# A change to a kernel

A Trainium2 kernel in raw Bass. Each change is traced through the code before it is run; then its result is given, and at the end why.

## The inputs

From the reference program:

~~~python
kernel_name = 'mk_gnn_resnorm_d4_gnn_r8_260f5a'
~~~

The reference program's inputs, by name, type and shape:

~~~text
x: float32 [1250, 512]
src: int32 [21250]
dst: int32 [21250]
edge_attr_4: float32 [21250, 4]
edge_attr_8: float32 [21250, 8]
L0_gnn_W_gat: float32 [512, 512]
L0_gnn_att_src: float32 [8, 64]
L0_gnn_att_dst: float32 [8, 64]
L0_gnn_gat_bias: float32 [512]
L0_gnn_bn_gamma: float32 [512]
L0_gnn_bn_beta: float32 [512]
L0_gnn_W_skip: float32 [512, 512]
L0_gnn_b_skip: float32 [512]
L1_gnn_W_up0: float32 [128, 128]
L1_gnn_W_up1: float32 [128, 128]
L1_gnn_W_mlp1: float32 [8, 64]
L1_gnn_W_mlp2: float32 [64, 64]
L1_gnn_W_mlp3: float32 [64, 64]
L1_gnn_W_mlp4: float32 [64, 512]
L1_gnn_W_out0: float32 [256, 128]
L1_gnn_W_out1: float32 [256, 128]
L2_gnn_W: float32 [512, 512]
L2_gnn_a: float32 [1024, 1]
L2_gnn_base_w: float32 [512, 512]
L2_gnn_spline_w: float32 [512, 512, 8]
L3_gnn_w: float32 [512, 1024]
~~~

## The kernel

This version passes the check below. Parts that the changes do not touch are left out, as marked.

~~~python
import numpy as np
import concourse.bass as bass
from concourse import mybir
from contextlib import ExitStack
N, D, E = 1250, 512, 21250
H, C = 8, 64
MUL, HID = 128, 64
NP, NB = 125, 10
KT = D // 128
EC = E // NP
GT = 4
GS = GT * 128
# ... lines 13 to 15 left out
R_DL, R_SRCF, R_SRCI, R_Y, R_F = 0, 1, 2, 4, 8
NEG = -1.0e30
# ... lines 18 to 50 left out
HB = NB // 2
# ... lines 52 to 55 left out
        self.eng, self.sem, self.n, self.i, self.per, self.at = eng, sem, 0, None, 0, 0
# ... lines 57 to 69 left out
        self.i, self.per, self.at = i, per, 0
# ... lines 71 to 73 left out
        self.i, self.at = None, 0
def build(nc, a, out):
# ... lines 76 to 83 left out
    with ctx:
# ... lines 85 to 88 left out
        def sem(name):
            return ctx.enter_context(nc.semaphore(name))
# ... lines 91 to 110 left out
        sel_r = sb("sel_r", [128, 2 * H])
# ... lines 112 to 115 left out
        ident = sb("ident", [128, 128])
        upper = sb("upper", [128, 128])
        ones = sb("ones", [128, 192])
# ... lines 119 to 122 left out
        epsc = sb("epsc", [128, 1])
# ... lines 124 to 136 left out
        def at(off, shape, dt=f32):
            size = int(np.prod(shape[1:]))
            words = size if dt in (f32, f32r, i32, u32) else (size + 1) // 2
            assert off + words <= ARENA
            v = arena[:shape[0], off:off + words]
            if dt != f32:
                v = v.bitcast(dt)
            if len(shape) == 3:
                v = v.rearrange("p (a b) -> p a b", a=shape[1])
            if len(shape) == 4:
                v = v.rearrange("p (a b c) -> p a b c", a=shape[1], b=shape[2])
            return v
        PS = ctx.enter_context(nc.psum_tensor("PS", [128, 8, 512], f32))
# ... lines 150 to 159 left out
        EMP = NT // 4
# ... lines 161 to 180 left out
        sc = sb("sc", [NP, NB, 2 * H])
# ... lines 182 to 184 left out
        uv = sb("uv", [NP, NB, 2 * H])
# ... lines 186 to 237 left out
        w_up0, w_up1 = at(25504, [128, MUL]), at(25632, [128, MUL])
        w_m4 = at(25952, [128, 4 * MUL])
        w_o0, w_o1 = at(26464, [128, 2, MUL]), at(26720, [128, 2, MUL])
        msgT = at(10240, [128, 8, NDB * DB])
        gidx = sb("gidx", [128, 2, TP], u32)
# ... lines 243 to 256 stand in the diff
        rden2 = at(21700, [128, N])
        Psum = at(25500, [NP, N])
        w_sp = at(12500, [128, 2, KT * D])
        basis_at = [at(o, [128, KT * HB * NP]) for o in (27000, 5000)]
# ... lines 261 to 291 left out
        s_cols_cp = sem("s_cols_cp")
# ... lines 293 to 325 left out
        s_l2_agg = sem("s_l2_agg")
        s_l2_cp = sem("s_l2_cp")
# ... lines 328 to 332 left out
        s_mt_cp = sem("s_mt_cp")
# ... lines 334 to 349 left out
        s_r4_ps = sem("s_r4_ps")
        s_psum_ok = sem("s_psum_ok")
# ... lines 352 to 367 left out
        s_skip_ps = sem("s_skip_ps")
        s_sort_ok = sem("s_sort_ok")
        s_lane_ok = sem("s_lane_ok")
        s_lane_cp = sem("s_lane_cp")
# ... lines 372 to 378 stand in the diff
        s_t_ok = sem("s_t_ok")
        s_tot_ok = sem("s_tot_ok")
        s_tpw_ps = sem("s_tpw_ps")
        s_uv2_in = sem("s_uv2_in")
# ... lines 383 to 398 left out
        s_r4_cp = sem("s_r4_cp")
# ... lines 400 to 410 left out
        s_y1_cp = sem("s_y1_cp")
# ... lines 412 to 453 left out
        mm_no = {key: k + 1 for k, key in enumerate(products_in_order())}
        silu_no = {key: k + 1 for k, key in enumerate(silus_in_order())}
        def hid3_of(m):
            return hid3_end if m >= NM - 2 else hid3
        def hid2(n):
            return hid2_of[n // 2 % 2][:, n % 2, :]
        def kview(w):
            return w.rearrange("(k p) n -> p k n", p=128)
# ... lines 462 to 467 stand in the diff
        def _(sp):
            sp.dma_start(dsti, a["dst"].rearrange("(p e) -> p e", p=NP)).then_inc(s_dst_in, 16)
            sp.dma_start(srci, a["src"].rearrange("(p e) -> p e", p=NP)).then_inc(s_rec_in, 16)
            sp.dma_start(a4, a["edge_attr_4"].rearrange("(p e) k -> p e k", p=NP)).then_inc(s_rec_in, 16)
# ... lines 472 to 474 left out
            for q, name in enumerate(("L0_gnn_att_src", "L0_gnn_att_dst")):
# ... lines 476 to 480 left out
            flat = recs.rearrange("(q p e) k -> q p (e k)", p=128, e=EMP)
            for q in range(NQ):
                sp.dma_start(flat[q], empty.rearrange("p e k -> p (e k)")).then_inc(s_recs_clear, 16)
# ... lines 484 to 491 left out
            for q, name in enumerate(("L0_gnn_gat_bias", "L0_gnn_bn_gamma", "L0_gnn_bn_beta")):
# ... lines 493 to 497 left out
            def load_row(h):
                sp.dma_start(as_b[:, h % 2, :], as_rows[h:h + 1, :].to_broadcast([NP, N])).then_inc(s_asb_in0, 16)
# ... lines 500 to 513 left out
            for q in range(2):
                sp.dma_start(UV[:, 1, q, :], uv_rows[1 + q * H:2 + q * H, :].to_broadcast([NP, N])).then_inc(s_uv_in1, 16)
            with sp.Fori(0, H // 2 - 1) as i:
                for par in range(2):
                    sp.wait_ge(s_uv_free, i * 2 + (par + 3))
                    for q in range(2):
                        sp.dma_start(UV[:, par, q, :], uv_rows[bass.ds(i * 2 + (par + 2 + q * H), 1), :].to_broadcast([NP, N]))\
# ... lines 521 to 556 left out
            sp.wait_ge(s_psum_ok, NB)
# ... lines 558 to 583 left out
        def _(pool):
            pool.memset(upper[:], 1.0)
            pool.memset(ident[:], 0.0)
            pool.memset(ones[:], 1.0)
            pool.memset(epsc[:], EPS)
# ... lines 589 to 594 left out
            pool.memset(wa2[:], 0.0)
# ... lines 596 to 609 left out
            pool.affine_select(out=ident[:], in_=ident[:], compare_op=ALU.not_equal, fill=1.0, base=0,
# ... lines 611 to 620 left out
            for h in range(HROWS + 2, H):
                pool.wait_ge(s_asb_free, h + 1)
                pool.nop(nofuse=True)
                pool.dma_start(as_b[:, h % 2, :], as_rows[h:h + 1, :].to_broadcast([NP, N]))\
# ... lines 625 to 656 left out
            pool.dma_start(rrow[0:C, :], rec_rows[H - 2:H - 1, :].to_broadcast([C, N])).then_inc(s_den_io, 16)
# ... lines 658 to 690 left out
        def _(pe):
# ... lines 692 to 699 left out
            t.matmul(PS[:, 1, 64:64 + NDB], ones[:NP, 0:128], tot_e[:], start=True, stop=True).then_inc(s_order_ps, 1)
            def count_order():
                pe.wait_ge(s_tot_ok, 2)
                t.matmul(PS[:NP, 0, 0:NBK], upper[:NP, :NP], tot, start=True, stop=True)
                t.matmul(PS[:, 0, 32:32 + NBK], ones[:NP, 0:128], tot, start=True, stop=True).then_inc(s_order_ps, 1)
# ... lines 705 to 727 left out
            def quad_rows(w, xt, q, bank, done):
                n0, n1 = q * 512, min(N, (q + 1) * 512)
                for k in range(KT):
                    ins = t.matmul(PS[32 * k:32 * k + 32, bank, 0:n1 - n0], w[:, k, :], xt[:, k, n0:n1], start=True, stop=True,
                                   tile_position=(0, 32 * k))
                ins.then_inc(done, 1)
            def row_part(q):
                if q == 2:
                    pe.wait_ge(s_r4_cp, 2)
                pe.wait_ge(s_r4_cp, q + 1)
                n0, n1 = q * 512, min(N, (q + 1) * 512)
                t.matmul(PS[:2 * H, 2 + q % 2, 0:n1 - n0], sel_r[:NP], rows4[:, n0:n1], start=True, stop=True).then_inc(s_rows_ps, 1)
# ... lines 740 to 767 left out
            t.matmul(PS[:NBK, 3, 8:9], gbase[0:1, :], ones[0:1, 0:1], start=True, stop=True).then_inc(s_gc_ps, 1)
            for j in range(ROUNDS):
# ... lines 770 to 777 left out
                if j == ROUNDS - 3:
                    pe.wait_ge(s_r4_cp, 1)
                    quad_rows(wa, xT, 2, 2, s_r4_ps)
                if j == ROUNDS - 2:
                    pe.wait_ge(s_r4_cp, 3)
# ... lines 783 to 817 left out
            for n in range(NPAIR):
# ... lines 819 to 825 left out
                if n == SKIP0:
                    pe.wait_ge(s_cols_cp, 1)
                if n >= SKIP0 and (n - SKIP0) % 2 == 0 and (n - SKIP0) // 2 < NB * (KT + 1):
                    skip_part((n - SKIP0) // 2 // (KT + 1), (n - SKIP0) // 2 % (KT + 1) - 1)
            def max_rows(h):
                if h >= 2:
                    pe.wait_ge(s_asb_free, h + 1)
                for q in range(3):
                    n0, n1 = q * 512, min(N, (q + 1) * 512)
# ... lines 835 to 916 left out
            pe.wait_ge(s_uv2_in, 6)
            pe.wait_ge(s_hid_ok, silu_no[3, NM - 1])
            uv_transposes(uv, 2 * H, s_uvt_ps, 5)
            pe.wait_ge(s_uvrow_ok, 1)
            pe.wait_ge(s_hs1_ok, 1)
            def den_columns():
                pe.wait_ge(s_head_free, H + 2)
                for b in range(NB):
                    ins = t.matmul(PS[:NP, 7, b:b + 1], drow[C:C + 1, b * NP:(b + 1) * NP], ones[C:C + 1, 0:1],
                                   start=True, stop=True, tile_position=(C, 0))
                ins.then_inc(s_den_ps, 1)
            def rec_rows():
                pe.wait_ge(s_rrow_ok, H // 2 + 1)
                for b in range(NB):
                    ins = t.matmul(PS[C:2 * C, b // 4, (b % 4) * NP:(b % 4 + 1) * NP],
                                   rcol[:, 1, b:b + 1].to_broadcast([NP, C]), ident[:NP, :NP], start=True, stop=True,
                                   tile_position=(0, C))
                ins.then_inc(s_den_ps, 1)
            def products_of_head(i, par):
                pe.wait_ge(s_hs_ok, i * 2 + (par + 1))
                pe.wait_ge(s_head_free, i * 2 + (par + 1))
                for sblk in range(NB):
                    pe.wait_ge(s_p_ok, i * (2 * NB) + (par * NB + sblk + 1))
                    for q in range(3):
                        n0, n1 = q * 512, min(N, (q + 1) * 512)
                        ins = t.matmul(PS[:, 3 * par + q, 0:n1 - n0], hs[:, sblk, par * C:par * C + 2 * C],
                                       wt[:, sblk % WR, n0:n1], start=(sblk == 0), stop=(sblk == NB - 1))
# ... lines 944 to 949 left out
            def back(b):
# ... lines 951 to 954 left out
                for k in range(KT):
                    ins = t.transpose(PS[:NP, 6 + b % 2, k * 128:(k + 1) * 128], OT[:, k, b * NP:(b + 1) * NP], ident[:])
                ins.then_inc(s_o_ps, 1)
            def x1_transposes(b):
# ... lines 959 to 961 left out
                for k in range(4):
                    src = x_sb[:, b, 0:MUL] if k == 0 else x_sb[:, b, MUL + k - 1:D:3]
                    ins = t.transpose(PS[:, 4 + b % 2, k * 128:k * 128 + NP], src, ident[:NP, :NP])
# ... lines 965 to 975 left out
            def w2_transposed(c):
                if c >= 1:
                    pe.wait_ge(s_wa_cp, KT + c + 1)
                for k in range(KT):
                    ins = t.transpose(PS[:, c % 2, k * 128:(k + 1) * 128], w_l2[:, k, c * 128:(c + 1) * 128], ident[:])
                ins.then_inc(s_wt_ps, 1)
            pe.wait_ge(s_gelu_ok, 1)
            for b in range(NB + 3):
                if b == 5:
                    pe.wait_ge(s_wl2_in, 32)
                    t.transpose(PS[:, 1, 0:2 * KT], a2r[:], ident[:2 * KT, :2 * KT]).then_inc(s_wt_ps, 1)
# ... lines 987 to 1002 left out
            def tpw(k, buf, n):
                pe.wait_ge(s_prod_ok, n + TP - 2)
                for q in range(2):
                    r = slice(q * HID, (q + 1) * HID)
                    t.matmul(PS[:, tpw_bank[(2 * k + q) % 4], :], h3[r, buf, k * 128:(k + 1) * 128], w_m4[r, :], start=True, stop=True,
                             tile_position=(q * HID, 0)).then_inc(s_tpw_ps, 1)
            def scat(m, n):
                pe.wait_ge(s_prod_ok, n + (TP + 1))
                pe.wait_ge(s_sel_ok, n + (2 * TP + 1))
                s, bank = m % 4, out_bank[m % 4]
                for v, quad, c0, c1, o0, start, stop in (
# ... lines 1014 to 1017 left out
                    w = (c1 - c0) * MUL
                    ins = t.matmul(PS[quad * DB:(quad + 1) * DB, bank, o0 * MUL:o0 * MUL + w], sel4[:, s, v * DB:(v + 1) * DB],
                                   prod[:, s, c0 * MUL:c1 * MUL], start=start, stop=stop, tile_position=(0, quad * DB))
# ... lines 1021 to 1039 left out
            def x2_transposes(b):
# ... lines 1041 to 1043 left out
                for k in range(KT):
                    ins = t.transpose(PS[:, 6 + b % 2, k * 128:k * 128 + NP], x_sb[:, b, k * 128:(k + 1) * 128], ident[:NP, :NP])
                ins.then_inc(s_xt_ps, 1)
            def msg_transposes(b):
                for h in range(2):
                    if b >= 2:
                        pe.wait_ge(s_mt_cp, 2 * (b - 2) + h + 1)
                    for k in range(4):
                        c0 = (4 * b + k) * 256 + h * 128
                        ins = t.transpose(PS[:, 2 * (b % 2) + h, k * 128:(k + 1) * 128], acc[:, c0:c0 + 128], ident[:])
                    ins.then_inc(s_mt_ps, 1)
            msg_transposes(0)
            for b in range(NB):
                if b + 1 < NB:
                    msg_transposes(b + 1)
                pe.wait_ge(s_mt_cp, 2 * (b + 1))
                if b == 0:
                    pe.wait_ge(s_wo_ok, 1)
                if b >= 2:
                    pe.wait_ge(s_y1_cp, b - 1)
                for q, pair in enumerate(((0, 7), (2, 4), (6, 1), (3, 5))):
                    for n, (c, w) in enumerate(zip(pair, (w_o0, w_o0) if q == 0 else (w_o1, w_o1))):
                        ins = t.matmul(PS[:NP, 4 + b % 2, q * MUL:(q + 1) * MUL], msgT[:, c, b * NP:(b + 1) * NP], w[:, n, :],
                                       start=(n == 0), stop=(n == 1))
# ... lines 1068 to 1130 stand in the diff
                                w[:, k * D:(k + 1) * D], start=(first and k == 0), stop=False, skip_group_check=True)
            def spline_step(half, i, par):
                slot = 1 - par
                pe.wait_ge(s_wsp_in0 if slot == 0 else s_wsp_in1, i * 16 + 16 * (4 * half + 1))
                pe.wait_ge(s_basis_ok, i * 2 + (NSPL * half + par + 1))
# ... lines 1136 to 1156 left out
            for i in range(NSPL // 2):
                for par in range(2):
                    spline_step(1, i, par)
                    if 2 * i + par == NSPL - 2:
                        pe.wait_ge(s_big_ok, 1)
                        t.matmul(PS[:NP, 0, 0:NB], upper[:NP, :NP], big[:], start=True, stop=True)
                        t.matmul(PS[:NP, 0, 16:16 + NB], ones[:NP, 0:NP], big[:], start=True, stop=True).then_inc(s_big_ps, 1)
            def x3_transposes(b):
# ... lines 1165 to 1167 left out
                for k in range(KT):
                    ins = t.transpose(PS[:, 1 + b % 2, k * 128:k * 128 + NP], x_sb[:, b, k * 128:(k + 1) * 128], ident[:NP, :NP])
# ... lines 1170 to 1173 left out
            for q in range(2):
                ins = t.matmul(PS[:, 0, 32 + q:33 + q], blist[:, q, :], ones[:NP, 0:1],
# ... lines 1176 to 1225 left out
        def _(act):
# ... lines 1227 to 1229 left out
            def ln_sqrt(layer, b):
                act.wait_ge(s_ln_var, (layer - 1) * NB + b + 1)
                A(rstd[:, b:b + 1], mv[:, b, 1:2], ACT.Sqrt, bias=epsc[:NP, :]).then_inc(s_ln_sd, 1)
            def evac_T(dst, done, copied, banks, n0, layer, then):
                if layer:
                    ln_sqrt(layer, 0)
                for b in range(NB):
                    if layer and b + 1 < NB:
                        ln_sqrt(layer, b + 1)
                    act.wait_ge(done, n0 + b + 1)
                    A(dst[:, :, b * NP:(b + 1) * NP],
                      PS[:, banks[b % 2], :].rearrange("p (k n) -> p k n", k=KT)[:, :, 0:NP], ACT.Copy).then_inc(copied, 1)
# ... lines 1242 to 1245 left out
            def evac_uv(dst, nr, b0, ok, done):
                act.wait_ge(done, 1)
                for q in range(3):
                    n0, n1 = q * 4 * NP, min(N, (q + 1) * 4 * NP)
                    ins = A(dst[:, n0:n1], PS[:nr, b0 + q, 0:n1 - n0], ACT.Copy)
                ins.then_inc(ok, 1)
            def scale_lanes(j):
# ... lines 1253 to 1255 left out
                for n in range(SB):
                    r, e, c = (j % SBUFS) * PR + n // 2, n % 2, j * SB + n
                    ins = A(lane_dl[:, r, :, e], lane_oh[:, r, :, e], ACT.Copy, scale=dl1[:, c:c + 1])
                ins.then_inc(s_lane_cp, 1)
            def gat_out(b):
                act.wait_ge(s_h_ps, b + 1)
                A(h_sb[:, b, :], PS[:NP, 6 + b % 2, :], ACT.Copy).then_inc(s_h_cp, 1)
            def w_transposed(c):
                act.wait_ge(s_wt_ps, c + 1)
                A(wgT[:, c, :], PS[:, 2 + c % 2, :], ACT.Copy).then_inc(s_wa_cp, 1)
            for b in range(NB):
                act.wait_ge(s_xt_ps, b + 1)
                A(xT[:, :, b * NP:(b + 1) * NP],
                  PS[:, 4 + b % 2, :].rearrange("p (k n) -> p k n", k=KT)[:, :, 0:NP], ACT.Copy).then_inc(s_xt_cp, 1)
# ... lines 1270 to 1275 left out
            A(wa[:, :, 0:2 * H], PS[:, 2, 0:KT * 2 * H].rearrange("p (k n) -> p k n", k=KT), ACT.Copy).then_inc(s_wa_cp, 1)
            for b in range(HB, NB - 2):
                gat_out(b)
            def quad_out(q, bank):
                n0, n1 = q * 512, min(N, (q + 1) * 512)
                act.wait_ge(s_r4_ps, q + 1)
                A(rows4[:, n0:n1], PS[:NP, bank, 0:n1 - n0], ACT.Copy).then_inc(s_r4_cp, 1)
            def rows_out(q):
                n0, n1 = q * 512, min(N, (q + 1) * 512)
                act.wait_ge(s_rows_ps, q + 1)
                A(rows16[:, n0:n1], PS[:2 * H, 2 + q % 2, 0:n1 - n0], ACT.Copy).then_inc(s_rows_cp, 1)
# ... lines 1287 to 1300 left out
            def counts_out(n):
# ... lines 1302 to 1305 left out
                A(cnt_ev[:, n % 3, :], psv, ACT.Copy).then_inc(s_cnt_left, 1)
            def skip_out(b):
                act.wait_ge(s_skip_ps, b + 1)
                A(x_sb[:, b, :], PS[:NP, 6 + b % 2, :], ACT.Copy).then_inc(s_skip_cp, 1)
            for n in range(NPAIR):
                counts_out(n)
                if n == 1:
                    act.wait_ge(s_cols_ps, 1)
                    A(sc[:].rearrange("p b n -> p (b n)"), PS[:NP, 6, 0:NB * 2 * H], ACT.Copy).then_inc(s_cols_cp, 1)
# ... lines 1315 to 1317 left out
            def cast_counts(b):
                if b >= 2:
                    act.wait_ge(s_cntt_ps, 3 * (b - 1))
                A(cnt_f[:, b % 2, :], cd[:, b, :], ACT.Copy).then_inc(s_cntf_ok, 1)
            act.wait_ge(s_cnt_flushed, NPAIR)
            cast_counts(0)
            for b in range(NB):
                if b + 1 < NB:
                    cast_counts(b + 1)
                for q in range(3):
                    u, j0, j1 = 3 * b + q, 4 * q, min(NB, 4 * q + 4)
                    act.wait_ge(s_cntt_ps, u + 1)
                    A(cnt_s[:, j0:j1, b * NP:(b + 1) * NP],
                      PS[:NP, 6 + u % 2, 0:(j1 - j0) * NP].rearrange("p (j n) -> p j n", n=NP), ACT.Copy).then_inc(s_cnts_cp, 1)
# ... lines 1332 to 1338 left out
            def feat_in(blk):
# ... lines 1340 to 1343 left out
                A(fT[:, blk % 2, 0:w], PS[:, 0, 0:w], ACT.Copy).then_inc(s_ft_cp, 1)
            def silu1(m):
                w, s = width(m // 2) * 128, 2 * m % 4
                act.wait_ge(s_mlp_ps, max(mm_no[1, 2 * m + 1], mm_no[2, 2 * m - 3] if m >= 2 else 0))
                A(hid1[:, s:s + 2, 0:w], PS[:, s:s + 2, 0:w], ACT.Silu, scale=sc0).then_inc(s_hid_ok, 1)
            def silu2(m):
                w = width(m // 2) * 128
                act.wait_ge(s_mlp_ps, max(mm_no[2, 2 * m + 1], mm_no[3, 2 * m - 3] if m >= 2 else 0))
                A(hid2_of[m % 2][:, :, 0:w], PS[:, 4:6, 0:w], ACT.Silu, scale=sc1).then_inc(s_hid_ok, 1)
            def silu3(m):
# ... lines 1354 to 1358 left out
                A(hid3_of(m)[:, s:s + 2, 0:w], PS[:, 6:8, 0:w], ACT.Silu, scale=sc1).then_inc(s_hid_ok, 1)
            def rows_in(dst, q, n):
                for c in range(3):
                    n0, n1 = c * 4 * NP, min(N, (c + 1) * 4 * NP)
                    act.wait_ge(s_uvt2_ps, n + 3 * q + c + 1)
                    A(dst[:, q, n0:n1], PS[:NP, 3 * q + c, 0:n1 - n0], ACT.Copy).then_inc(s_uv2_in, 1)
            def first_features(par):
                A(hs[:, :, par * 2 * C:par * 2 * C + C], h_sb.rearrange("p b (h c) -> p b h c", h=H)[:, :, par, :], ACT.Copy)\
# ... lines 1367 to 1384 left out
            A(expw[:], epsc[0:1, 0:1], ACT.Exp, scale=0.0)
            def evac_head(h, i, par, last=False):
# ... lines 1387 to 1391 left out
                ins = A(drow[num:num + 1, :], pv[den:den + 1, :], ACT.Copy)
                if last:
                    ins.then_inc(s_head_free, 1)
                A(OT[num:num + C, bass.ds(i, 1), :].rearrange("p a n -> p (a n)"), pv[num:num + C, :], ACT.Copy)\
                    .then_inc(s_head_free, 1)
            h5 = h_sb.rearrange("p b (h c) -> p b h c", h=H)
            def next_features(h, par):
                act.wait_ge(s_pv_done, h * NB + WR)
                c0 = (1 - par) * 2 * C
                A(hs[:, :, c0:c0 + C], h5[:, :, bass.ds(h + 1, 1), :].rearrange("p b h c -> p b (h c)"), ACT.Copy)\
                    .then_inc(s_hs_ok, 1)
            def act_head(h, par, before, fill):
                for sblk in range(NB):
                    act.wait_ge(s_t_ok, h * NB + (sblk + 1))
                    A(wt[:, sblk % WR, :], wt[:, sblk % WR, :], ACT.Exp, bias=c2[:, par, sblk:sblk + 1]).then_inc(s_e_ok, 1)
# ... lines 1407 to 1422 left out
            def gelu(k, n0):
                o_k = OT[:, k, n0:n0 + N // 2]
                return A(o_k, o_k, ACT.Gelu, scale=scl1[:, k:k + 1], bias=shf1[:, k:k + 1])
            for part, ks in enumerate((range(KT - 1), range(KT - 1, KT))):
                k0, k1 = ks[0], ks[-1] + 1
                act.wait_ge(s_var_ok, part + 1)
                A(scl1[:, k0:k1], mv1[:, k0:k1, 1], ACT.Sqrt, bias=epsc[:, :]).then_inc(s_bnsd_ok, 1)
# ... lines 1430 to 1436 left out
            def xup_out(b):
# ... lines 1438 to 1440 left out
                A(xup_st[:, b % 2, :], PS[:NP, 2 + b % 2, :], ACT.Copy, scale=float(MUL) ** -0.5).then_inc(s_xup_cp, 1)
                if b == 3:
                    act.wait_ge(s_wt_ps, KT + 2)
                    A(a2[:].rearrange("p q t -> p (q t)"), PS[:, 1, 0:2 * KT], ACT.Copy).then_inc(s_wa_cp, 1)
                if 4 <= b < 4 + KT:
                    act.wait_ge(s_wt_ps, KT + (b - 4) + 3)
                    A(w2T[:, b - 4, :], PS[:, b % 2, :], ACT.Copy).then_inc(s_wa_cp, 1)
            evac_T(xT1, s_xt_ps, s_xt_cp, (4, 5), NB, 1, xup_out)
            act.wait_ge(s_wt_ps, 2 * KT + 3)
            A(wa2[:, :, 0:2], PS[:, 5, 0:KT * 2].rearrange("p (k n) -> p k n", k=KT), ACT.Copy).then_inc(s_wa_cp, 1)
            act.wait_ge(s_w1_in, 16 * 6)
            A(w_o0[:, 1, :], w_o0[:, 1, :], ACT.Copy, scale=3.0 ** -0.5).then_inc(s_wo_ok, 1)
            def scaled_onehots(m, par, n, n4, group):
# ... lines 1454 to 1456 left out
                if m % 4 == 0:
# ... lines 1458 to 1463 left out
                    A(eq4[:, m // 4, :], eq4[:, m // 4, :], ACT.Relu, scale=-1.0, bias=1.0).then_inc(s_eq_ok, 1)
                    act.wait_ge(s_eq_ok, n4 + n4)
                act.wait_ge(s_scat_done, n + 1)
                for y in range(4):
                    ins = A(sel4[:, s, y * DB:(y + 1) * DB], eq4[:, m // 4, s * DB:(s + 1) * DB], ACT.Copy,
                            scale=gslot[:, par, c + R_Y + y:c + R_Y + y + 1])
# ... lines 1470 to 1474 left out
            def x2_in(b):
                act.wait_ge(s_xt_ps, 2 * NB + b + 1)
                A(xT2[:, :, b * NP:(b + 1) * NP],
                  PS[:, 6 + b % 2, :].rearrange("p (k n) -> p k n", k=KT)[:, :, 0:NP], ACT.Copy).then_inc(s_xt_cp, 1)
            m5 = msgT.rearrange("p (h j) (b n) -> p h j b n", h=2, n=DB)
            def msg_in(b):
                for h in range(2):
# ... lines 1482 to 1487 stand in the diff
                    ln_sqrt(2, b - 1)
# ... lines 1489 to 1529 stand in the diff
                av = aggT[:, :, half * HW:(half + 1) * HW]
                if half == 0:
                    act.wait_ge(s_aggT_ok, KT - 1)
                    A(as3(silu_at[0])[:, 0:KT - 1, :], av[:, 0:KT - 1, :], ACT.Silu).then_inc(s_silu_ok, 1)
# ... lines 1534 to 1538 left out
                with act.Fori(0, NSPL // 2) as i:
                    for par in range(2):
                        act.wait_ge(s_cslot_ok, i * 2 + (8 * half + par + 1))
                        A(as3(sv), av, ACT.Abs, scale=KAPPA / STEP, bias=cslot[:, par:par + 1]).then_inc(s_sv_ok, 1)
# ... lines 1543 to 1546 left out
            def z_out(b):
                act.wait_ge(s_z_ps, b + 1)
                A(z_hi[:NP, b, :], PS[:NP, ZB[b % len(ZB)], :], ACT.Copy).then_inc(s_z_cp, 1)
            def kept_counts(k):
                A(cnt50[:NP, k, :], cnt_s[:, k, :], ACT.Copy, scale=keep[:, k:k + 1]).then_inc(s_p3_ok, 1)
# ... lines 1552 to 1554 left out
            def x3_in(b):
                act.wait_ge(s_xt_ps, 3 * NB + b + 1)
                A(xT3[:, :, b * NP:(b + 1) * NP],
                  PS[:, 1 + b % 2, :].rearrange("p (k n) -> p k n", k=KT)[:, :, 0:NP], ACT.Copy).then_inc(s_xt_cp, 1)
# ... lines 1559 to 1579 left out
            A(big_z[:], big_zrow, ACT.Copy).then_inc(s_z_cp, 1)
# ... lines 1581 to 1583 left out
        def _(dve):
# ... lines 1585 to 1614 left out
            link(v.tensor_tensor_scan(gend_e[:], ones[:, :NDB], ngf_e[:], 0.0, ALU.mult, ALU.add))
# ... lines 1616 to 1620 left out
            link(v.tensor_copy(pair_e[:], base_e[:].unsqueeze(2).to_broadcast([NP, NDB, 2])))
# ... lines 1622 to 1624 left out
            link(v.tensor_tensor(as_pairs(val_s), as_pairs(cum_e), pair_e[:].unsqueeze(2).to_broadcast([NP, NDB, EC // 2, 2]),
# ... lines 1626 to 1628 left out
            while m > 1:
                hf = m // 2
                link(v.tensor_tensor(val_e[:, 0:hf, :], val_e[:, 0:hf, :], val_e[:, m - hf:m, :], ALU.add))
                m -= hf
# ... lines 1633 to 1658 left out
            link(v.tensor_tensor_scan(gend, ones[:, :NBK], ngf, 0.0, ALU.mult, ALU.add))
# ... lines 1660 to 1664 left out
            link(v.tensor_copy(pair_k[:], base.unsqueeze(2).to_broadcast([NP, NBK, 2])))
            val_s = val_k.bitcast(i16)
            link(v.tensor_tensor(as_pairs(val_s), as_pairs(cum_k), pair_k[:].unsqueeze(2).to_broadcast([NP, NBK, EC // 2, 2]), ALU.add))
            link(v.tensor_tensor(val_s, val_s, mask_k, ALU.mult))
            m = NBK
            while m > 1:
                hf = m // 2
                link(v.tensor_tensor(val_k[:, 0:hf, :], val_k[:, 0:hf, :], val_k[:, m - hf:m, :], ALU.add))
                m -= hf
# ... lines 1674 to 1678 left out
            v.tensor_reduce(sel_r[:], ident[:].rearrange("p (k r) -> p r k", k=KT)[:, 0:2 * H, :], X, ALU.add)
            dve.wait_ge(s_recs_clear, 16 * NQ)
            for j in range(ROUNDS):
                if j >= SBUFS:
                    dve.wait_ge(s_order_ps, 3 + j - SBUFS)
                rs = slice((j % SBUFS) * PR, (j % SBUFS + 1) * PR)
                def of_pairs(vals, width):
                    return vals[:, j * SB:(j + 1) * SB].rearrange("p (a t) -> p a t", t=2).unsqueeze(2)\
                        .to_broadcast([NP, PR, width, 2])
                def numbers(width):
                    return iota2[:NP, 0:2 * width].rearrange("p (c t) -> p c t", t=2).unsqueeze(1).to_broadcast([NP, PR, width, 2])
# ... lines 1690 to 1718 left out
            def dst_onehots(w):
                if w >= 2:
                    dve.wait_ge(s_cnt_ps, WP * (w - 1))
                v.tensor_tensor(oh_dst[:, w % 2 * WP:(w % 2 + 1) * WP],
                                iota2[:, 0:2 * NP].rearrange("p (c t) -> p c t", t=2).unsqueeze(1).to_broadcast([128, WP, NP, 2]),
                                srt_d[:, 2 * WP * w:2 * WP * (w + 1)].rearrange("p (a t) -> p a t", t=2).unsqueeze(2)
                                .to_broadcast([128, WP, NP, 2]), ALU.is_equal).then_inc(s_oha_ok, 1)
# ... lines 1726 to 1794 left out
            dve.wait_ge(s_uv2_in, 6)
# ... lines 1796 to 1891 left out
            def layernorm(layer, add, had=0):
                n0 = (layer - 1) * NB
                for b in range(NB + 1):
# ... lines 1895 to 1897 left out
                    if b >= 1:
                        dve.wait_ge(s_ln_sd, n0 + b)
# ... lines 1900 to 1902 left out
                dve.wait_ge(s_x_ok, n0 + NB)
# ... lines 1904 to 1909 left out
            for b in range(NB):
                d = cnt_s[:, b, b * NP:(b + 1) * NP]
                ins = v.tensor_tensor(d, d, ident[:NP, :NP], ALU.subtract)
# ... lines 1913 to 1924 left out
            def scalar_products(j):
# ... lines 1926 to 1930 left out
                v.tensor_tensor(pr[:, :, :, 0, :], w[:, :, :, 0, :], xg[:, :, 0:1, :].to_broadcast([128, 2, 2, MUL]), ALU.mult)
            def vector_products(j):
                xg, w, pr = of_pair(j)
                v.tensor_tensor(pr[:, :, :, 1:4, :], w[:, :, :, 1, :].unsqueeze(3).to_broadcast([128, 2, 2, 3, MUL]),
                                xg[:, :, 1:4, :].unsqueeze(2).to_broadcast([128, 2, 2, 3, MUL]), ALU.mult).then_inc(s_prod_ok, 2)
# ... lines 1936 to 1958 left out
            def add2(b):
                dve.wait_ge(s_y1_ps, b + 1)
                v.scalar_tensor_tensor(x_sb[:, b, 0:MUL], PS[:NP, 4 + b % 2, 0:MUL], oscale, x_sb[:, b, 0:MUL], ALU.mult, ALU.add)
                xv = x_sb[:, b, MUL:D].rearrange("p (u m) -> p m u", m=3)
                v.scalar_tensor_tensor(xv, PS[:NP, 4 + b % 2, MUL:D].rearrange("p (m u) -> p m u", m=3), oscale, xv,
                                       ALU.mult, ALU.add).then_inc(s_y1_cp, 1)
# ... lines 1965 to 1978 stand in the diff
                    dve.wait_ge(s_cols_cp, 2)
                link(v.tensor_tensor(mt2[:, bs], mx1[:, bs], sc[:, bs, 0], ALU.add))
                link(v.scalar_tensor_tensor(mt2[:, bs], mt2[:, bs], SLOPE, mt2[:, bs], ALU.mult, ALU.max))
                v.tensor_tensor(uv[:, bs, 0], sc[:, bs, 0], mt2[:, bs], ALU.subtract)
                link(v.scalar_tensor_tensor(uv[:, bs, 1], sc[:, bs, 0], SLOPE, mt2[:, bs], ALU.mult, ALU.subtract))
                dve.sem_inc(s_uv2_ok, 1)
# ... lines 1985 to 2020 stand in the diff
                                rden2[:, cols], ALU.mult).then_inc(s_aggT_ok, 1)
            dve.wait_ge(s_aggT_ok, KT + 1)
            def basis_step(half, i, par):
                slot = 1 - par
                v.tensor_copy(cslot[:, par:par + 1], cen[:, bass.ds(i * 2 + par, 1)]).then_inc(s_cslot_ok, 1)
# ... lines 2026 to 2046 left out
            for i in range(NSPL // 2):
                for par in range(2):
                    basis_step(1, i, par)
                    n = 2 * i + par
                    if 1 <= n <= HB:
                        ks = slice(2 * (n - 1), 2 * n)
# ... lines 2053 to 2067 left out
            def list_big():
# ... lines 2069 to 2071 left out
                link(v.tensor_tensor_scan(bend[:], ones[:NP, :NB], btot[:], 0.0, ALU.mult, ALU.add))
                link(v.tensor_tensor(bslot[:], bend[:], btot[:], ALU.subtract))
                link(v.tensor_tensor(bslot[:], bslot[:], PS[:NP, 0, 0:NB], ALU.add))
                link(v.tensor_tensor(bsel[:], bslot[:].unsqueeze(2).to_broadcast([NP, NB, MAXBIG]),
                                     iota_dst[:NP, 0:MAXBIG].unsqueeze(1).to_broadcast([NP, NB, MAXBIG]), ALU.is_equal))
                link(v.tensor_tensor(bsel[:], bsel[:], big[:].unsqueeze(2).to_broadcast([NP, NB, MAXBIG]), ALU.mult))
                link(v.tensor_tensor(bnode[:], bsel[:], node_no[:].unsqueeze(2).to_broadcast([NP, NB, MAXBIG]), ALU.mult))
                v.tensor_reduce(bred[:, 0, :], bnode[:].rearrange("p k r -> p r k"), X, ALU.add)
                link(v.tensor_reduce(bred[:, 1, :], bsel[:].rearrange("p k r -> p r k"), X, ALU.add))
                v.tensor_copy(blist[:].rearrange("p q (g r) -> p q g r", g=4)[:, :, :, 0:MAXBIG],
                              bred[:].unsqueeze(2).to_broadcast([NP, 2, 4, MAXBIG])).then_inc(s_big_ok, 1)
            def index_big():
                dve.wait_ge(s_big_ps, 2)
                v.tensor_copy(bidx_c[:], PS[:, 0, 32:33])
                for g in range(4):
                    r = slice(32 * g, 32 * g + 32)
# ... lines 2088 to 2150 left out
~~~

## The check

Each version is built for the chip and then run in the instruction-level simulator with its race detector on. The run must end, and the outputs must be finite and agree with the reference within bounds. A version can fail by a data race, a semaphore race, a deadlock, NaN or inf, wrong values, a read of memory that it has not written, or a refusal by the build. The simulator fills memory that was never written with NaN and refuses most reads of bytes that still belong to an earlier tile.

## Change 1, to the kernel above

~~~diff
--- before.py
+++ after.py
@@ -243,14 +243,13 @@
         gslot = sb("gslot", [128, 2, TP * RW])
         P50 = at(0, [NP, NB, N])
         UV2 = at(12500, [NP, 2, N])
-        t2, e2 = at(15000, [NP, 2, HB * NP]), at(23000, [NP, 2, HB * NP])
+        t2, e2 = at(27100, [NP, 2, HB * NP]), at(23000, [NP, 2, HB * NP])
         wa2 = sb("wa2", [128, KT, 32])
         rows4b = at(0, [128, N])
         w_l2, w2T = at(26976, [128, KT, D]), at(20600, [128, KT, D])
         expw = sb("expw", [1, 1])
         a2r, a2 = sb("a2r", [2 * KT, 128]), sb("a2", [128, 2, KT])
         xT2 = at(20480, [128, KT, N])
-        st_b = at(10800, [NP, N])
         nomask2 = at(12100, [NP, NB, N], bf16)
         junk2 = at(18800, [NP, 2, N], bf16)
         aggT = at(16600, [128, KT, N])
@@ -372,7 +371,6 @@
         s_wt_ps = sem("s_wt_ps")
         s_sp_free = sem("s_sp_free")
         s_sq2_ok = sem("s_sq2_ok")
-        s_st_ok = sem("s_st_ok")
         s_st_ps = sem("s_st_ps")
         s_sv_ok = sem("s_sv_ok")
         s_t2_ok = sem("s_t2_ok")
@@ -462,6 +460,10 @@
         DEN_IO = 96 * (H // 2 - 1)
         def y2_bank(half, b):
             return (b + 6 + 5 * half) % 8
+        def pieces(f):
+            o0, o1 = f * HB * NP, (f + 1) * HB * NP
+            cut = o1 // 512 * 512
+            return ((o0, cut), (cut, o1)) if o0 < cut < o1 else ((o0, o1),)
         def bass_row(v, p):
             return v.rearrange("(a n) -> a n", a=1).to_broadcast([p, v.shape[0]])
         @block.sync
@@ -1068,63 +1070,67 @@
                 ins.then_inc(s_y1_ps, 1)
                 if b >= 2:
                     x2_transposes(b - 2)
+            def score_row(q):
+                n0, n1 = q * 512, min(N, (q + 1) * 512)
+                pe.wait_ge(s_r4_cp, 4 + q)
+                t.matmul(PS[:NP, q, 0:n1 - n0], sel_r[:, 1:2].to_broadcast([128, NP]), rows4b[:, n0:n1], start=True, stop=True)\
+                    .then_inc(s_st_ps, 1)
+            pe.wait_ge(s_mt_cp, 2 * NB)
+            quad_rows(wa2, xT2, 0, 3, s_r4_ps)
             for b in range(NB - 2, NB):
                 x2_transposes(b)
+            score_row(0)
+            pe.wait_ge(s_y1_cp, NB)
             pe.wait_ge(s_xt_cp, 3 * NB - 1)
-            quad_rows(wa2, xT2, 0, 0, s_r4_ps)
-            quad_rows(wa2, xT2, 1, 1, s_r4_ps)
+            quad_rows(wa2, xT2, 1, 4, s_r4_ps)
             pe.wait_ge(s_xt_cp, 3 * NB)
-            quad_rows(wa2, xT2, 2, 2, s_r4_ps)
-            for q in range(3):
-                n0, n1 = q * 512, min(N, (q + 1) * 512)
-                pe.wait_ge(s_r4_cp, 4 + q)
-                t.matmul(PS[:NP, 3 + q, 0:n1 - n0], sel_r[:, 1:2].to_broadcast([128, NP]), rows4b[:, n0:n1], start=True, stop=True)\
-                    .then_inc(s_st_ps, 1)
+            quad_rows(wa2, xT2, 2, 5, s_r4_ps)
+            score_row(1)
+            score_row(2)
             for b in range(NB):
-                ins = t.matmul(PS[:NP, 6, b * 2:(b + 1) * 2], rows4b[:, b * NP:(b + 1) * NP], sel_r[:, 0:2], start=True, stop=True)
+                ins = t.matmul(PS[:NP, 3, b * 2:(b + 1) * 2], rows4b[:, b * NP:(b + 1) * NP], sel_r[:, 0:2], start=True, stop=True)
             ins.then_inc(s_cols_ps, 1)
             def half_rows(hf):
                 pe.wait_ge(s_uv2_ok, hf + 1)
                 for q in range(2):
                     for j in range(HB):
-                        ins = t.matmul(PS[:NP, 4 * hf + 2 * q + j // 4, (j % 4) * NP:(j % 4 + 1) * NP],
-                                       uv[:, hf * HB + j, q:q + 1].to_broadcast([NP, NP]), ident[:NP, :NP], start=True, stop=True)
+                        ins = t.transpose(PS[:NP, 4 * (1 - hf) + 2 * q + j // 4, (j % 4) * NP:(j % 4 + 1) * NP],
+                                          uv[:, hf * HB + j, q:q + 1].to_broadcast([NP, NP]), ident[:NP, :NP])
                         if j >= 3:
                             ins.then_inc(s_uvt2_ps, 1)
-            pe.wait_ge(s_st_ok, 3)
-            half_rows(0)
-            half_rows(1)
-            def agg_part(w, b0, k, c0=0, c1=N):
-                for q in range(-(-(c1 - c0) // 512)):
-                    n0, n1 = c0 + q * 512, min(c1, c0 + (q + 1) * 512)
-                    ins = t.matmul(PS[:, b0 + q, 0:n1 - n0], w, P50[:, k, n0:n1], start=(k == 0), stop=(k == NB - 1))
-                return ins
             def x_feat(k, f):
                 return x_sb[:, k, f * 128:(f + 1) * 128]
+            def half_part(hf, k, f):
+                for o0, o1 in pieces(f):
+                    c0 = hf * HB * NP + o0 - f * HB * NP
+                    ins = t.matmul(PS[:, 4 * (1 - hf) + o0 // 512, o0 % 512:o0 % 512 + o1 - o0], x_feat(k, f), P50[:, k, c0:c0 + o1 - o0],
+                                   start=(k == 0 and o0 % 512 == 0), stop=(k == NB - 1), skip_group_check=True)
+                if k == NB - 1 and f == KT - 2:
+                    ins.then_inc(s_l2_agg, 1)
+            def column_sums():
+                pe.wait_ge(s_l2_cp, 6)
+                pe.wait_ge(s_psum_ok, NB - 1)
+                for q in range(3):
+                    n0, n1 = q * 512, min(N, (q + 1) * 512)
+                    ins = t.matmul(PS[:, q, 0:n1 - n0], ones[:NP, 0:128], Psum[:, n0:n1], start=True, stop=True)
+                ins.then_inc(s_l2_agg, 1)
+            half_rows(0)
             for hf in range(2):
                 pe.wait_ge(s_uv2_in, 6 + 4 * (hf + 1))
                 for k in range(NB):
                     pe.wait_ge(s_p2_ok, hf * NB + k + 1)
-                    for f in range(2):
-                        ins = agg_part(x_feat(k, f), 4 * hf + 2 * f, k, hf * HB * NP, (hf + 1) * HB * NP)
-                        if k == NB - 1:
-                            ins.then_inc(s_l2_agg, 1)
-            def column_sums():
-                pe.wait_ge(s_l2_cp, 4)
-                pe.wait_ge(s_psum_ok, NB - 1)
-                for q in range(3):
-                    n0, n1 = q * 512, min(N, (q + 1) * 512)
-                    ins = t.matmul(PS[:, 5 + q, 0:n1 - n0], ones[:NP, 0:128], Psum[:, n0:n1], start=True, stop=True)
-                ins.then_inc(s_l2_agg, 1)
-            pe.wait_ge(s_l2_cp, 2)
-            for k in range(NB):
-                ins = agg_part(x_feat(k, 2), 0, k)
-                if k == 6:
+                    for f in range(KT - 1):
+                        half_part(hf, k, f)
+                    if hf == 0 and k == NB - 3:
+                        half_rows(1)
+            pe.wait_ge(s_l2_cp, 3)
+            for u, (k, q) in enumerate([(0, 1), (0, 2), (1, 1), (1, 2), (0, 0), (1, 0)] + [(k, q) for k in range(2, NB) for q in range(3)]):
+                if u == 4:
+                    pe.wait_ge(s_l2_cp, 6)
+                if u == 6:
                     column_sums()
-            ins.then_inc(s_l2_agg, 1)
-            pe.wait_ge(s_psum_ok, NB)
-            for k in range(NB):
-                ins = agg_part(x_feat(k, 3), 3, k)
+                n0, n1 = q * 512, min(N, (q + 1) * 512)
+                ins = t.matmul(PS[:, 3 + q, 0:n1 - n0], x_feat(k, KT - 1), P50[:, k, n0:n1], start=(k == 0), stop=(k == NB - 1))
             ins.then_inc(s_l2_agg, 1)
             def spline_product(half, b, k, lhs, w, first):
                 return t.matmul(PS[:NP, y2_bank(half, b), :], lhs[:, (k * HB + b) * NP:(k * HB + b + 1) * NP],
@@ -1482,6 +1488,10 @@
                     act.wait_ge(s_mt_ps, 2 * b + h + 1)
                     A(m5[:, h, :, 4 * b:4 * b + 4, :].rearrange("p j b n -> p b j n"),
                       PS[:, 2 * (b % 2) + h, :].rearrange("p (b j n) -> p b j n", b=4, n=DB), ACT.Copy).then_inc(s_mt_cp, 1)
+            def score_parts(q, bank):
+                n0, n1 = q * 512, min(N, (q + 1) * 512)
+                act.wait_ge(s_r4_ps, 4 + q)
+                A(rows4b[:, n0:n1], PS[:, bank, 0:n1 - n0], ACT.Copy).then_inc(s_r4_cp, 1)
             for b in range(NB):
                 msg_in(b)
                 if b >= 1:
@@ -1489,41 +1499,35 @@
                 if b >= 3:
                     x2_in(b - 3)
             ln_sqrt(2, NB - 1)
-            for b in range(NB - 3, NB):
-                x2_in(b)
-            for q in range(3):
-                n0, n1 = q * 512, min(N, (q + 1) * 512)
-                act.wait_ge(s_r4_ps, 4 + q)
-                A(rows4b[:, n0:n1], PS[:, q, 0:n1 - n0], ACT.Copy).then_inc(s_r4_cp, 1)
-            for q in range(3):
-                n0, n1 = q * 512, min(N, (q + 1) * 512)
-                act.wait_ge(s_st_ps, q + 1)
-                A(st_b[:, n0:n1], PS[:NP, 3 + q, 0:n1 - n0], ACT.Copy).then_inc(s_st_ok, 1)
+            x2_in(NB - 3)
+            score_parts(0, 3)
+            x2_in(NB - 2)
+            x2_in(NB - 1)
+            score_parts(1, 4)
+            score_parts(2, 5)
             act.wait_ge(s_cols_ps, 2)
-            A(sc[:, :, 0:2], PS[:NP, 6, 0:NB * 2].rearrange("p (b n) -> p b n", n=2), ACT.Copy).then_inc(s_cols_cp, 1)
+            A(sc[:, :, 0:2], PS[:NP, 3, 0:NB * 2].rearrange("p (b n) -> p b n", n=2), ACT.Copy).then_inc(s_cols_cp, 1)
+            A(expw[:], epsc[0:1, 0:1], ACT.Exp, scale=0.0)
             HW = HB * NP
             def half_rows(hf):
                 for q in range(2):
                     for c in range(2):
                         n0, n1 = hf * HW + c * 4 * NP, hf * HW + min(HB, 4 * (c + 1)) * NP
                         act.wait_ge(s_uvt2_ps, 6 + 4 * hf + 2 * q + c + 1)
-                        A(UV2[:, q, n0:n1], PS[:NP, 4 * hf + 2 * q + c, 0:n1 - n0], ACT.Copy).then_inc(s_uv2_in, 1)
+                        A(UV2[:, q, n0:n1], PS[:NP, 4 * (1 - hf) + 2 * q + c, 0:n1 - n0], ACT.Copy).then_inc(s_uv2_in, 1)
             half_rows(0)
             for u in range(2 * NB):
                 act.wait_ge(s_t2_ok, u + 1)
                 if u >= 2:
                     act.wait_ge(s_p2_ok, u - 1)
                 A(e2[:, u % 2, :], t2[:, u % 2, :], ACT.Exp, bias=c2[:, 0, u % NB:u % NB + 1]).then_inc(s_e2_ok, 1)
-                if u == 2:
+                if u == NB - 1:
                     half_rows(1)
             for hf in range(2):
-                for f in range(2):
-                    b0 = 4 * hf + 2 * f
-                    act.wait_ge(s_l2_agg, 2 * hf + f + 1)
-                    A(aggT[:, f, hf * HW:(hf + 1) * HW], PS[:, b0:b0 + 2, :].rearrange("p a n -> p (a n)")[:, 0:HW], ACT.Copy)\
-                        .then_inc(s_l2_cp, 1)
-            act.wait_ge(s_l2_agg, 6)
-            A(aggT[:, 2, :], PS[:, 0:3, :].rearrange("p a n -> p (a n)")[:, 0:N], ACT.Copy).then_inc(s_l2_cp, 1)
+                act.wait_ge(s_l2_agg, hf + 1)
+                for f in range(KT - 1):
+                    flat = PS[:, 4 * (1 - hf):4 * (1 - hf) + 4, :].rearrange("p a n -> p (a n)")
+                    A(aggT[:, f, hf * HW:(hf + 1) * HW], flat[:, f * HW:(f + 1) * HW], ACT.Copy).then_inc(s_l2_cp, 1)
             def as3(v):
                 return v.rearrange("p (k n) -> p k n", k=KT)
             for half in range(2):
@@ -1965,14 +1969,15 @@
                 dve.wait_ge(s_y1_cp, b + 1)
             layernorm(2, add2)
             link(v.tensor_scalar(nomask2, cnt_s[:], 0.0, NEG, ALU.is_equal, ALU.mult))
-            dve.wait_ge(s_st_ok, 3)
+            dve.wait_ge(s_st_ps, 3)
+            scores = PS[:NP, 0:3, :].rearrange("p a n -> p (a n)")[:, 0:N]
             HW = HB * NP
             mt2 = at(27000, [NP, NB])
             def half_terms(hf):
                 bs = slice(hf * HB, (hf + 1) * HB)
                 for b in range(hf * HB, (hf + 1) * HB):
                     (link if b % HB in (0, HB - 1) else ch.trail)(
-                         v.tensor_tensor_reduce(out=junk2[:, b % 2, :], in0=nomask2[:, b, :], in1=st_b, scale=1.0, scalar=NEG,
+                         v.tensor_tensor_reduce(out=junk2[:, b % 2, :], in0=nomask2[:, b, :], in1=scores, scale=1.0, scalar=NEG,
                                                 op0=ALU.add, op1=ALU.max, accum_out=mx1[:, b:b + 1]))
                 link(v.scalar_tensor_tensor(mx1[:, bs], mx1[:, bs], 0.5 * NEG, mx1[:, bs], ALU.is_gt, ALU.mult))
                 if hf == 0:
@@ -1985,36 +1990,41 @@
             half_terms(0)
             v.tensor_scalar(c8[:, 0, :], sc[:, :, 1], 1.0 - SLOPE, None, ALU.mult)
             link(v.tensor_scalar(c2[:, 0, :], sc[:, :, 1], SLOPE, None, ALU.mult))
-            half_terms(1)
             dve.sem_inc(s_sp_free, 1)
             def add_tile(j):
                 dve.wait_ge(s_p2_ok, NB + j + 1)
                 if j >= 2:
                     dve.wait_ge(s_psum_ok, j - 1)
                 v.tensor_tensor(Psum, P50[:, 0, :] if j == 1 else Psum, P50[:, j, :], ALU.add).then_inc(s_psum_ok, 1)
-            for u in range(2 * NB + 1):
-                if u % NB == 0 and u < 2 * NB:
-                    dve.wait_ge(s_uv2_in, 10 + 4 * (u // NB))
-                if u < 2 * NB:
+            def half_tiles(hf):
+                for u in range(hf * NB, (hf + 1) * NB + 1):
+                    if u % NB == 0 and u == hf * NB:
+                        dve.wait_ge(s_uv2_in, 10 + 4 * hf)
+                    half_step(u, hf)
+            def half_step(u, hf):
+                if u < (hf + 1) * NB:
                     cols = slice(u // NB * HW, (u // NB + 1) * HW)
                     t_tile(t2[:, u % 2, :], UV2[:, 0, cols], UV2[:, 1, cols], c8[:, 0, u % NB:u % NB + 1], s_t2_ok)
-                if u >= 1:
-                    k, cols = (u - 1) % NB, slice((u - 1) // NB * HW, ((u - 1) // NB + 1) * HW)
+                if u > hf * NB:
+                    k, cols = (u - 1) % NB, slice(hf * HW, (hf + 1) * HW)
                     dve.wait_ge(s_e2_ok, u)
                     p_tile(P50[:, k, cols], e2[:, (u - 1) % 2, :], cd[:, k, cols], s_p2_ok)
+            half_tiles(0)
+            half_terms(1)
+            half_tiles(1)
             for j in range(1, NB):
                 add_tile(j)
             link(v.tensor_reduce(deg[:], cd, X, ALU.add))
             link(v.tensor_scalar(cen[:], cen[:], -KAPPA, KAPPA * (1.0 + 1.0 / STEP), ALU.mult, ALU.add))
-            dve.wait_ge(s_l2_agg, 5)
-            ins = v.tensor_scalar(rden2, PS[:, 5:8, :].rearrange("p a n -> p (a n)")[:, 0:N], 0.5, None, ALU.max)
+            dve.wait_ge(s_l2_agg, 3)
+            ins = v.tensor_scalar(rden2, PS[:, 0:3, :].rearrange("p a n -> p (a n)")[:, 0:N], 0.5, None, ALU.max)
             ins.then_inc(s_psum_ok, 1)
             dve.wait_ge(s_psum_ok, NB)
             link(v.reciprocal(rden2, rden2))
             for f in range(KT - 1):
-                dve.wait_ge(s_l2_cp, f + 3)
+                dve.wait_ge(s_l2_cp, f + KT)
                 v.tensor_tensor(aggT[:, f, :], aggT[:, f, :], rden2, ALU.mult).then_inc(s_aggT_ok, 1)
-            dve.wait_ge(s_l2_agg, 7)
+            dve.wait_ge(s_l2_agg, 4)
             for half in range(2):
                 cols = slice(half * HB * NP, (half + 1) * HB * NP)
                 v.tensor_tensor(aggT[:, KT - 1, cols], PS[:, 3:6, :].rearrange("p a n -> p (a n)")[:, cols],
~~~

### Trace

1. The hunks, in order.
 - Buffers: `t2` moves from arena word 15000 to 27100; `st_b` at 10800 goes.
 - `s_st_ok` goes; `pieces(f)` is added.
 - PE: `quad_rows` for `wa2` moves to banks 3, 4, 5; `score_row(q)` writes banks 0, 1, 2; the column scores go to bank 3. `half_rows(hf)` becomes a transpose into banks 4(1-hf).. . Features 0 to 2 aggregate per half in 4 banks; feature 3 uses banks 3 to 5; column sums use banks 0 to 2.
 - ACT: `score_parts`, a dummy Exp, new banks, `half_rows(1)` at u = 9, three copies per half.
 - DVE: `scores` is read from PSUM; `half_terms(1)` moves between two `half_tiles`; counts on `s_l2_agg` and `s_l2_cp` change.

2. Arena words.
 - `t2` is 2·625 = 1250 words, 27100 to 28350. `mt2` ends at 27010. `basis_at[0]` is 27000 to 29500, so the arena already reaches past `t2`.
 - `w_l2` (26976 to 29024) is last read in `w2_transposed`, before these tiles are made. DVE writes the basis only after `s_e2_ok` 20, when ACT has read every `t2` tile.
 - Why the move: `nomask2` is 12100 to 18350 at 625 words per block. `half_terms(1)` reads blocks 5 to 9, words 15225 to 18350, and now does so after the first ten tiles. The old `t2` at 15000 would have hit them.
 - In that window the writes are `UV2` half 0 (within 12500 to 15000), `P50` (0 to 12500), `e2` (23000 to 24250) and `t2`. None touches 15225 to 18350 or `junk2` (18800 to 20050).
 - `aggT` (16600 to 21600) does overlap, but ACT writes it after its twentieth Exp, which needs `s_t2_ok` 20, past `half_terms(1)`.

3. PE before the scores. `pe.wait_ge(s_mt_cp, 2 * NB)` frees banks 0 to 3 from the message copies, so `quad_rows(wa2, xT2, 0, 3, ...)` may write bank 3.
 - Does `xT2` hold columns 0 to 511? They are blocks 0 to 4. `x2_transposes(7)` reuses bank 7 of block 5, and its guard is in left-out lines; a wait that protects that reuse means blocks 0 to 5 are copied.
 - `rows4b[:, 0:512]` at words 0 to 511 is written after `s_r4_ps` 4, which follows all message transposes. Other users of those words are left out.
 - Part 1 needs blocks 4 to 8: `s_xt_cp` 29 gives them. `s_y1_cp` 10 frees banks 4 and 5 from `add2`. Part 2 waits for 30.

4. Is there a cycle around `score_parts(0, 3)`? ACT order is x2_in(7), part 0, x2_in(8), x2_in(9), part 1, part 2. PE issues quad 0, transposes 8 and 9, score row 0, quad 1, quad 2. Transpose 9 needs bank 7 from x2_in(7), which precedes part 0. Every ACT wait is for an earlier PE item; no cycle.
 - Counts: `s_r4_cp` goes 4, 5, 6, matched by `4 + q`. Score row 0 waits for 4, so bank 3 is drained before the column matmuls.

5. DVE reads `scores` = banks 0 to 2, 1250 contiguous fp32 elements, after `s_st_ps` 3. `in0` is SBUF, so one tensor input comes from PSUM, which the Trainium skill's PSUM page allows VectorE.
 - Who writes banks 0 to 2 next? `half_rows(1)`, after `s_uv2_ok` 2, which comes after `half_terms(1)`. Half 0 uses banks 4 to 7 only. Bank 3's column scores are copied before `s_cols_cp` 2, which `half_terms(0)` waits on. No collision.

6. `t.transpose(out, uv.to_broadcast([NP, NP]), ident)`: out = in.T @ identity, so out[m, n] = uv[n], the row the matmul gave. Output is [125, 125] fp32 in one bank. Increments occur at j = 3 and 4, four per half, for ACT's 7..10 and 11..14. ACT reads bank 4(1-hf)+2q+c, the same bank as PE's j//4. The banks 4 to 7 were freed by `s_r4_cp` 5, 6 and `s_xt_cp` 30.

7. `pieces`, HB·NP = 625.
 - f=0: (0,512), (512,625). f=1: (625,1024), (1024,1250). f=2: (1250,1536), (1536,1875).
 - Start is set at k = 0 where o0 % 512 == 0: o0 = 0, 512, 1024, 1536, the first write in each of the four banks.
 - Do 625 and 1250 without start go wrong? The PSUM page says the start clears the whole bank's bits, so these disjoint columns find clear bits, overwrite at k = 0 and add later. No second start falls in a bank. This closes.
 - P50 columns: c0 = hf·625 + o0 - 625f; for f=1, second piece, 399 + 625hf for 226 columns, ending at 625(hf+1). Correct.
 - The copy reads `flat[:, f * HW:(f + 1) * HW]`, the same packing.

8. The middle handshake.
 - DVE `half_tiles(0)`: u = 0..10; at u = 10 it only makes the tile of k = 9, after `s_e2_ok` 10. ACT issues Exp 9, then waits in `half_rows(1)`.
 - DVE then gives `s_uv2_ok` 2. PE, after k = 7 (`s_p2_ok` 8), makes the rows; ACT copies, `s_uv2_in` becomes 14; DVE starts u = 10.
 - u = 10 writes `t2` slot 0, last read by Exp 8, covered by `s_e2_ok` 10. ACT at u = 10 needs `s_p2_ok` 9. u = 11 forms k = 0 after `s_e2_ok` 11. u = 20 forms k = 9 after 20. Twenty increments on each count.
 - PE half 0 waits `s_uv2_in` 10 before overwriting banks 4 to 7; half 1 waits 14 for banks 0 to 3.

9. `c8` and `c2` are written before the first tile, with `link` on `c2`. `s_sp_free` is now raised before `half_terms(1)`. Could an SP load hit `nomask2`? Its waiter is left out. The printed `w_sp` (12500 to 16596) overlaps `UV2` and the old `t2`, both used after the old increment too, so that increment alone could not have released `w_sp`; `sp.wait_ge(s_psum_ok, NB)` is the printed candidate. This stays a residual risk.

10. The end counts. `s_l2_agg`: 1 and 2 for the halves, 3 for the column sums, 4 for feature 3. `s_l2_cp`: 3, then 6.
 - Feature 3: u = 0..3 uses banks 4 and 5 after `s_l2_cp` 3; u = 4 takes bank 3 after 6; at u = 6 `column_sums` takes banks 0 to 2 with `s_psum_ok` 9, the nine `add_tile` increments. Each bank starts at k = 0 and is summed separately.
 - DVE waits 3, reads banks 0 to 2, raises `s_psum_ok` to 10. Features wait 4, 5, 6 (`f + KT`), the half-1 copy of each. Then 4 for banks 3 to 5.

11. PE's removed wait on `s_psum_ok` NB: who guards banks 0 to 2 before the layer-3 products (6, 7, 0, 1, 2)? Their input is the Silu of `aggT`, which ACT makes after `s_aggT_ok` 3, and DVE gives that after reading banks 0 to 2. PE's own wait on that input is left out, but the data need it.

12. The dummy Exp writes `expw`, read by none in the printed lines. The printed uses of `s_st_ok` are all removed.

13. No printed line leads to a failure. The riskiest new access is the DVE read of `scores` in banks 0 to 2 during half 0; PE's `pe.wait_ge(s_uv2_ok, hf + 1)` before `half_rows(1)` closes it. What remains are the unseen waiter of `s_sp_free` and the unseen tenants of words 0 to 511 and 27100 on. The forecast is a pass.

Verdict before the run: it passes the check (chance of passing: 82 in 100).

### Result

The version passed the check.

## Why change 1 passed

A near version failed with a data race:

~~~text
PsumBankConflict: PSUM bank conflict (core 0): Activation READ(PS) and the earlier PE WRITE(PS) both use PSUM bank 5, partitions 0-31, and nothing orders them: the earlier instruction is PE instruction #3866 and engine Activation is only synchronized with PE instructions through #3865.
Prior Instruction I-4053 :  PE Matmult out=[dt.float32@PS_set+2673:[[4096, 128], [1, 399]]] in=[dt.float32@arena_set+11250:[[29550, 125], [1, 399]], dt.float32@x_sb_set+4736:[[5120, 125], [1, 128]]] start_tensor_calc=False stop_tensor_calc=True tile_size=(128, 128) tile_position=(0, 0) 
[cut]
~~~

From that version to this one (the hunks that bear on the fault; 3 others are left out):

~~~diff
--- before.py
+++ after.py
@@ -1105,6 +1105,6 @@
                     c0 = hf * HB * NP + o0 - f * HB * NP
                     ins = t.matmul(PS[:, 4 * (1 - hf) + o0 // 512, o0 % 512:o0 % 512 + o1 - o0], x_feat(k, f), P50[:, k, c0:c0 + o1 - o0],
-                                   start=(k == 0), stop=(k == NB - 1), skip_group_check=True)
-                if k == NB - 1:
+                                   start=(k == 0 and o0 % 512 == 0), stop=(k == NB - 1), skip_group_check=True)
+                if k == NB - 1 and f == KT - 2:
                     ins.then_inc(s_l2_agg, 1)
             def column_sums():
@@ -1526,6 +1525,6 @@
                     half_rows(1)
             for hf in range(2):
+                act.wait_ge(s_l2_agg, hf + 1)
                 for f in range(KT - 1):
-                    act.wait_ge(s_l2_agg, (KT - 1) * hf + f + 1)
                     flat = PS[:, 4 * (1 - hf):4 * (1 - hf) + 4, :].rearrange("p a n -> p (a n)")
                     A(aggT[:, f, hf * HW:(hf + 1) * HW], flat[:, f * HW:(f + 1) * HW], ACT.Copy).then_inc(s_l2_cp, 1)
~~~

The weak place is packing three 625-column features into four banks. With `hf` = 0, feature 0 ends at column 113 of bank 5, and feature 1 begins there.

The near version raised `s_l2_agg` for each feature, and ACT waited for `(KT - 1) * hf + f + 1`. Its message names a PE write at `PS_set+2673`. That is 5·512 + 113, 399 columns wide, with `x_sb_set+4736` = 9·512 + 128: k = 9, f = 1, first piece. The reader is likely ACT's copy of feature 0, whose columns 512 to 624 lie in bank 5. Its wait covered PE only through #3865, and #3866 is the f = 1 piece.

The passing version increments only under `if k == NB - 1 and f == KT - 2:`, and ACT waits with `act.wait_ge(s_l2_agg, hf + 1)`. All writes of a half to its four banks then precede its three copies. The message states the conflict. The Trainium skill's PSUM page has the same rule: an ACT read and a PE write on one bank and quadrant collide, even at disjoint columns.

The near version also used `start=(k == 0)` on every piece. By the PSUM page, feature 1's start in bank 5 clears the bits of feature 0's 113 columns, so k = 1 overwrites their k = 0 term. `o0 % 512 == 0` prevents that.

On a chip. No chip run of this version is shown, and a pass in the simulator leaves that open.

The trace in hindsight. The forecast was right. Step 7 decided the accumulation half: starts at 0, 512, 1024 and 1536, with 625 and 1250 joining banks already started. It did not ask whether ACT may read a bank that the next feature still writes. Step 10 gives only "1 and 2 for the halves", so the risk that broke the near version was not closed in words, and step 13 named the read of `scores` as riskiest instead. Step 3 (bank 7 reuse guard, tenants of words 0 to 511), step 9 (waiter of `s_sp_free`) and step 11 (PE's wait on the Silu input) rested on left-out lines. The pass settles these for the simulator run only.

To carry over. When several results whose accumulation groups are open at once are packed so that two share a PSUM bank and quadrant, check both that no writer but the first there has `start`, and that the reader's wait covers the last writer of every bank it reads, including columns it does not use.
